# A change to a kernel

A Trainium2 kernel in raw Bass. Each change is traced through the code before it is run; then its result is given, and at the end why.

## The inputs

From the reference program:

~~~python
kernel_name = 'mk_vit_tower_cls_d2_tok_img768_r4_31c7b2'
~~~

The reference program's inputs, by name, type and shape:

~~~text
x: float32 [32, 3, 128, 128]
cls_tok: float32 [1, 1, 192]
L0_tok_a1_n1g: float32 [147]
L0_tok_a1_n1b: float32 [147]
L0_tok_a1_kqvw: float32 [147, 192]
L0_tok_a1_kqvb: float32 [192]
L0_tok_a1_projw: float32 [64, 64]
L0_tok_a1_projb: float32 [64]
L0_tok_a1_n2g: float32 [64]
L0_tok_a1_n2b: float32 [64]
L0_tok_a1_w1: float32 [64, 64]
L0_tok_a1_b1: float32 [64]
L0_tok_a1_w2: float32 [64, 64]
L0_tok_a1_b2: float32 [64]
L0_tok_a1_w: float32 [32, 64]
L0_tok_a2_n1g: float32 [576]
L0_tok_a2_n1b: float32 [576]
L0_tok_a2_kqvw: float32 [576, 192]
L0_tok_a2_kqvb: float32 [192]
L0_tok_a2_projw: float32 [64, 64]
L0_tok_a2_projb: float32 [64]
L0_tok_a2_n2g: float32 [64]
L0_tok_a2_n2b: float32 [64]
L0_tok_a2_w1: float32 [64, 64]
L0_tok_a2_b1: float32 [64]
L0_tok_a2_w2: float32 [64, 64]
L0_tok_a2_b2: float32 [64]
L0_tok_a2_w: float32 [32, 64]
L0_tok_proj_w: float32 [576, 192]
L0_tok_proj_b: float32 [192]
L0_attn_QW_w: float32 [192, 192]
L0_attn_QW_b: float32 [192]
L0_attn_KW_w: float32 [192, 192]
L0_attn_KW_b: float32 [192]
L0_attn_VW_w: float32 [192, 192]
L0_attn_VW_b: float32 [192]
L0_attn_OW_w: float32 [192, 192]
L0_attn_OW_b: float32 [192]
L0_ffn_ln1_g: float32 [192]
L0_ffn_ln1_b: float32 [192]
L0_ffn_qkv_w: float32 [576, 192]
L0_ffn_proj_w: float32 [192, 192]
L0_ffn_proj_b: float32 [192]
L0_ffn_ln2_g: float32 [192]
L0_ffn_ln2_b: float32 [192]
L0_ffn_gate_w: float32 [8, 192]
L0_ffn_gate_b: float32 [8]
L0_ffn_w1: float32 [8, 768, 192]
L0_ffn_b1: float32 [8, 768]
L0_ffn_w2: float32 [8, 192, 768]
L0_ffn_b2: float32 [8, 192]
L1_attn_A_w1: float32 [192, 384]
L1_attn_A_b1: float32 [384]
L1_attn_A_w2: float32 [384, 16]
L1_attn_A_b2: float32 [16]
L1_attn_B_w1: float32 [192, 384]
L1_attn_B_b1: float32 [384]
L1_attn_B_w2: float32 [384, 16]
L1_attn_B_b2: float32 [16]
L1_attn_C_w1: float32 [192, 384]
L1_attn_C_b1: float32 [384]
L1_attn_C_w2: float32 [384, 16]
L1_attn_C_b2: float32 [16]
L1_attn_d_w1: float32 [192, 192]
L1_attn_d_b1: float32 [192]
L1_attn_d_w2: float32 [192, 192]
L1_attn_d_b2: float32 [192]
L1_attn_D_param: float32 [192]
L1_attn_log_dt: float32 [192]
L1_ffn_Wg: float32 [8, 192]
L1_ffn_bg: float32 [8]
L1_ffn_W1: float32 [8, 469, 192]
L1_ffn_W2: float32 [8, 469, 192]
L1_ffn_W3: float32 [8, 192, 469]
~~~

## The kernel

This version passes the check below. Parts that the changes do not touch are left out, as marked.

~~~python
from contextlib import ExitStack
import concourse.bass as bass
from concourse import mybir
from concourse.alu_op_type import AluOpType as ALU
ACT = mybir.ActivationFunctionType
F32 = mybir.dt.float32
I32, U32 = mybir.dt.int32, mybir.dt.uint32
AX_X = mybir.AxisListType.X
PARTS = 128
BANK = 512
IMAGES, CHANNELS, SIDE = 32, 3, 128
EMB, FEATS = 64, 32
# ... lines 13 to 15 left out
def spread(ap, axis, n):
    shape = list(ap.shape)
    return ap.unsqueeze(axis).broadcast_to(shape[:axis] + [n] + shape[axis:])
def wait(eng, sem, n):
    if not isinstance(n, int) or n > 0:
        eng.wait_ge(sem, n)
class Stage:
    def __init__(self, nc, ctx, name):
        self.nc, self.ctx, self.name = nc, ctx, name
    def sbuf(self, name, shape, dtype=F32):
        return self.ctx.enter_context(self.nc.sbuf_tensor(f"{self.name}_{name}", shape, dtype))
    def psum(self):
        return self.ctx.enter_context(self.nc.psum_tensor(f"{self.name}_psum", [PARTS, 8 * BANK], F32))
    def sem(self, name):
        return self.nc.alloc_semaphore(name=f"{self.name}_{name}")
# ... lines 31 to 35 left out
class Later:
    KT = [(0, 128), (128, 128), (256, 128), (384, 128), (512, 65)]
    TAPS, DIM_IN = 9, 576
    def __init__(self, nc, ctx, src, w, pw, pb):
        self.nc, self.src, self.w, self.pw, self.pb = nc, src, w, pw, pb
        st = Stage(nc, ctx, "a2w")
# ... lines 42 to 48 left out
        self.mask = st.sbuf("mask", [PARTS, 4])
# ... lines 50 to 58 left out
        self.s_clear, self.s_w, self.s_raw, self.s_brow, self.s_gain, self.s_turn, self.s_wt, self.s_feat = (
            st.sem(n) for n in ("clear", "w", "raw", "brow", "gain", "turn", "wt", "feat"))
        self.s_x = [st.sem(f"x{p}") for p in range(2)]
# ... lines 62 to 172 left out
def patches(nc, name, image, rows_c, dst, w, later):
    quads, tiles, steps = 2, 8, IMAGES
    KERN, MAIN, REM, SLOT = 147, 126, 21, 32
# ... lines 176 to 181 left out
    with ExitStack() as ctx:
        st = Stage(nc, ctx, name)
        ps = st.psum()
# ... lines 185 to 194 left out
        X = [st.sbuf(f"X{p}", [PARTS, 21, 35]) for p in range(2)]
# ... lines 196 to 201 left out
        mask = st.sbuf("mask", [PARTS, 4])
# ... lines 203 to 207 left out
        s = {n: st.sem(n) for n in names}
# ... lines 209 to 231 left out
        def scale(pool, i, p):
# ... lines 233 to 236 left out
            nc.gpsimd.tensor_tensor(R[:, :, 1:1 + REM].rearrange("p t (a b) -> p t a b", b=7), windows(p, 18, 3),
                                    spread(spread(rstd[:], 2, 3), 3, 7), ALU.mult).then_inc(s["tail"], 1)
            wait(pool, s["tm0"], i)
            wait(pool, s["tm1"], i)
            nc.gpsimd.tensor_tensor(H[:].rearrange("p t (a b) -> p t a b", b=7), windows(p, 0, 18),
                                    spread(spread(rstd[:], 2, 18), 3, 7), ALU.mult).then_inc(s["norm"], 1)
        def copy(eng, i, p):
            eng.dma_start(dram(rows_c, i * IMG + 2 * LINE, [(SIDE, CHANNELS), (LINE, SIDE), (1, SIDE)]),
                          dram(image, i * (CHANNELS * SIDE * SIDE), [(SIDE * SIDE, CHANNELS), (SIDE, SIDE), (1, SIDE)])).then_inc(s["copied%d" % p], 16)
# ... lines 246 to 253 left out
        with ExitStack() as ctx2:
            s2 = Stage(nc, ctx2, name + "_prep")
            s_w, s_v, s_id, s_small, s_clear, s_mask, s_raw, s_gain, s_mean, s_wide, s_kq, s_kqs, s_feat, s_wb, s_b1, s_row, s_gb, s_pad = (
                s2.sem(n) for n in ("w", "v", "id", "small", "clear", "mask", "raw", "gain", "mean", "wide", "kq", "kqs", "feat", "wb", "b1", "row", "gb", "pad"))
# ... lines 258 to 306 left out
            def _(act):
                copy(act, 0, 0)
                act.wait_ge(s["edge"], 1)
                for end in (0, SIDE + 2):
                    act.dma_start(dram(rows_c, end * LINE, [(IMG, IMAGES), (1, 2 * LINE)]), zeros[:]).then_inc(s_pad, 16)
# ... lines 312 to 317 left out
            def _(pool):
# ... lines 319 to 334 left out
                nc.gpsimd.memset(mask[:], 1.0).then_inc(s["ones"], 1)
# ... lines 336 to 344 left out
            def _(dve):
# ... lines 346 to 365 left out
                nc.vector.tensor_copy(gbp[:, MAIN:].rearrange("p (r s) -> p r s", s=SLOT)[:, :, 1:1 + REM].rearrange("p r (c x) -> p r c x", c=CHANNELS),
                                      spread(taken[:, 6], 1, 4)).then_inc(s_wide, 1)
# ... lines 368 to 374 left out
                nc.vector.tensor_scalar(W[0:MAIN, 0:3 * EMB], W[0:MAIN, 0:3 * EMB], gbm[0:MAIN, 0:1], None, ALU.mult).then_inc(s_gain, 1)
# ... lines 376 to 382 left out
                nc.vector.tensor_tensor(W[0:MAIN, 0:3 * EMB], W[0:MAIN, 0:3 * EMB], ps[0:MAIN, BANK:BANK + 3 * EMB], ALU.add).then_inc(s_gain, 1)
# ... lines 384 to 399 left out
            def _(pe):
                pe.wait_ge(s_id, 2)
                pe.wait_ge(s_wide, 4)
                nc.tensor.transpose(ps[0:MAIN, 2 * BANK + FEATS:2 * BANK + FEATS + 2], gbp[:, 0:MAIN], ident[0:2, 0:2]).then_inc(s_kq, 1)
                nc.tensor.transpose(ps[:, 2 * BANK + FEATS + 2:2 * BANK + FEATS + 4], gbp[:, MAIN:], ident[0:2, 0:2]).then_inc(s_kq, 1)
# ... lines 405 to 414 left out
                nc.tensor.matmul(main, Call[0:SLOT, 0:MAIN], Wrem[0:SLOT, 0:3 * EMB], start=False, stop=True).then_inc(s_mean, 1)
# ... lines 416 to 418 left out
                nc.tensor.transpose(ps[:, 3 * BANK:3 * BANK + MAIN], W[0:MAIN, 0:2 * EMB], ident[0:MAIN, 0:MAIN]).then_inc(s_kq, 1)
# ... lines 420 to 475 left out
        def _(sp):
            pic = 33 * 33 * EMB
            def border():
                sp.wait_ge(s["zero"], 1)
                sp.dma_start(dram(dst, 0, [(pic, IMAGES), (1, 33 * EMB)]), BDz[:]).then_inc(s["border"], 16)
# ... lines 481 to 509 left out
        def _(pool):
            def body(t, p):
# ... lines 512 to 514 left out
                if live(l):
# ... lines 516 to 519 left out
                    nc.gpsimd.tensor_tensor(yb[:], y[:], spread(b2[:], 1, tiles), ALU.add).then_inc(s["yb"], 1)
# ... lines 521 to 524 left out
        def _(dve):
# ... lines 526 to 528 left out
            nc.vector.tensor_copy(same[:], spread(one[:], 1, 4)).then_inc(s["same"], 1)
            def exponent(i, q):
# ... lines 531 to 536 left out
                nc.vector.tensor_tensor(z[:, :, tl, :].rearrange("p a t f -> p t a f"), KQ[q][:, :, 3 * EMB:COLS].rearrange("p t (a f) -> p t a f", a=2),
                                        spread(xd[:, tl, :], 3, FEATS), ALU.subtract).then_inc(s["z%d" % q], 1)
            def keep_kp(i):
                dve.wait_ge(s["kp"], i + 1)
                wait(dve, s["num"], 2 * i)
                nc.vector.tensor_tensor(BD[:], spread(KP, 1, 4), spread(mask[:], 2, EMB + 1), ALU.mult).then_inc(s["kps"], 1)
            def attend(i, p):
# ... lines 544 to 551 left out
                for b in range(2):
                    nc.vector.tensor_tensor(y[:, 4 * b:4 * b + 4, :], NUM[b][:, :, 0:EMB], spread(rden[:, b, :], 2, EMB), ALU.mult).then_inc(s["ymul"], 1)
# ... lines 554 to 564 left out
            def normalise2(i):
                dve.wait_ge(s["rstd2"], i + 1)
                wait(dve, s["yt"], i)
                nc.vector.tensor_tensor(yn[:], y[:], spread(rstd2[:], 2, EMB), ALU.mult).then_inc(s["norm2"], 1)
# ... lines 569 to 596 left out
        def _(act):
# ... lines 598 to 610 left out
            def body(t, p):
# ... lines 612 to 637 left out
                if live(t):
                    for q in range(quads):
                        act.wait_ge(s["tm%d" % q], t + 1)
                        wait(act, s["kq%d" % q], t)
                        nc.scalar.copy(hT[0:MAIN, q, :], ps[0:MAIN, q * BANK:(q + 1) * BANK]).then_inc(s["th%d" % q], 1)
# ... lines 643 to 652 left out
        def _(pe):
# ... lines 654 to 662 left out
            def turn_main(i, q):
# ... lines 664 to 668 left out
                for j in range(4):
                    last = nc.tensor.transpose(ps[0:MAIN, q * BANK + PARTS * j:q * BANK + PARTS * j + PARTS], H[:, 4 * q + j, :], ident[:])
# ... lines 671 to 676 left out
            def add_mains(i, tiles_):
                for q, j in tiles_:
                    last = nc.tensor.matmul(KQ[q][:, j, :], hT[0:MAIN, q, PARTS * j:PARTS * j + PARTS], W[0:MAIN, :], start=False, stop=True)
# ... lines 680 to 778 left out
DIM, SEQ, HALF = 192, 65, 96
TOKENS = IMAGES * SEQ
TILE, NTILE = 104, 20
def tokens(nc, later, dst, h0, cls, rows, known, ahead):
    tiles, steps, width = 4, IMAGES // 2, 577
# ... lines 784 to 789 left out
    with ExitStack() as ctx:
        st = Stage(nc, ctx, "a2")
        ps = st.psum()
        ident, W, PW, projw1, w1, w2, b1, b2 = later.ident, later.W, later.PW, later.projw1, later.w1, later.w2, later.b1, later.b2
        projb, mask, mhalf, epst, X = later.projb, later.mask, later.mhalf, later.epst, later.X
# ... lines 795 to 821 left out
        s = {n: st.sem(n) for n in names}
# ... lines 823 to 836 left out
        def _(sp):
# ... lines 838 to 866 left out
            sp.dma_start(dram(dst, 0, [(PIC, IMAGES), (1, 17 * EMB)]), later.BDz[0:IMAGES, 0:17 * EMB]).then_inc(s["border"], 16)
            sp.dma_start(dram(dst, 17 * EMB, [(PIC, IMAGES), (17 * EMB, 16), (1, EMB)]),
                         later.BDz[0:IMAGES, 0:16 * EMB].rearrange("p (a b) -> p a b", b=EMB)).then_inc(s["border"], 16)
            sp.dma_start(dram(h0, 0, [(SEQ * DIM, IMAGES), (1, DIM)]), dram(cls, 0, [(0, IMAGES), (1, DIM)])).then_inc(s["cls"], 16)
# ... lines 871 to 885 left out
        def _(pool):
# ... lines 887 to 905 left out
            def bias_v(i):
                pool.wait_ge(s["v"], i + 1)
                wait(pool, s["y"], i)
                nc.gpsimd.tensor_tensor(vp[:], v1[:, :, 0:EMB], spread(projb[:], 1, tiles), ALU.add).then_inc(s["vp"], 1)
            def bias_y(i):
                pool.wait_ge(s["y"], i + 1)
                wait(pool, s["fin"], i)
                nc.gpsimd.tensor_tensor(yb[:], y[:], spread(b2[:], 1, tiles), ALU.add).then_inc(s["yb"], 1)
# ... lines 914 to 922 left out
        def _(dve):
# ... lines 924 to 947 left out
            def exponent(i):
# ... lines 949 to 953 left out
                nc.vector.tensor_tensor(z[:].rearrange("p a t f -> p t a f"), KQ[:, :, 3 * EMB:COLS].rearrange("p t (a f) -> p t a f", a=2),
                                        spread(xd[:], 3, FEATS), ALU.subtract).then_inc(s["z"], 1)
            def keep_kp(i):
                dve.wait_ge(s["kp"], i + 1)
                wait(dve, s["num"], i)
                nc.vector.tensor_tensor(BD[:], spread(KP, 1, 4), spread(mask[:], 2, EMB + 1), ALU.mult).then_inc(s["bd"], 1)
            def attend(i):
# ... lines 961 to 967 left out
                nc.vector.tensor_tensor(y[:], NUM[:, :, 0:EMB], spread(rden[:], 2, EMB), ALU.mult).then_inc(s["ymul"], 1)
# ... lines 969 to 1035 left out
        def _(act):
# ... lines 1037 to 1057 left out
            def keep_kv(i):
                act.wait_ge(s["kv"], i + 1)
                wait(act, s["kp"], i)
                nc.scalar.copy(kvT[:].rearrange("p (i r) f -> p i r f", i=2), spread(KV.rearrange("p (i f) -> p i f", f=FEATS), 2, 2)).then_inc(s["kvs"], 1)
# ... lines 1062 to 1269 left out
HEADS = 12
class AttentionWeights:
    def __init__(self, nc, ctx, name, w, second):
        st = Stage(nc, ctx, name)
# ... lines 1274 to 1278 left out
        self.s_w = st.sem("w")
# ... lines 1280 to 1302 left out
def attention(nc, name, raw, rows, known, stats, w, wts, second, fetch=None, ahead=None):
    HG = 6
    with ExitStack() as ctx:
        st = Stage(nc, ctx, name)
        ident = st.sbuf("ident", [PARTS, PARTS])
        WO = st.sbuf("WO", [HALF + 1, 2, DIM])
        mask = st.sbuf("mask", [HALF, HG])
        qT = st.sbuf("qT", [HALF, 2, TOKENS])
        kT = st.sbuf("kT", [HALF, 2, TOKENS])
        own = st.sbuf("own", [HALF, 2])
# ... lines 1313 to 1318 stand in the diff
            xT = s2.sbuf("xT", [PARTS, 2, TOKENS])
            xn = s2.sbuf("xn", [TILE, NTILE, DIM])
            norm = NormedColumns(nc, s2, ps, None, rows, xT, ident, xn, raw=raw, known=known, halves=False)
            W = s2.sbuf("W", [PARTS, 2, 3 * PARTS + DIM])
            raw, bq, lnb, g = wts.raw, wts.bq, wts.lnb, wts.g
            rawo = s2.sbuf("rawo", [HALF, 2, DIM])
            vb = s2.sbuf("vb", [SEQ, DIM]) if second else wts.vb
            lnbs = s2.sbuf("lnbs", [PARTS, 2, SEQ]) if second else None
# ... lines 1327 to 1332 stand in the diff
            def made(b):
                if b < 2:
                    return ps[:, (WB + b) * BANK:(WB + b) * BANK + COLS]
                return ps[:, (WB + 2) * BANK:(WB + 4) * BANK].rearrange("p (h c) -> p h c", h=2)[:, :, 0:PART]
            def kept(to, b):
# ... lines 1338 to 1345 left out
            def _(pool):
                norm.constants(pool)
                nc.gpsimd.memset(mask[:], 1.0).then_inc(s_mask, 1)
                pool.wait_ge(s_mask, 1)
                nc.gpsimd.affine_select(out=mask[:], in_=mask[:], compare_op=ALU.is_ge, fill=0.0, base=0,
                                        pattern=[[-16, HG]], channel_multiplier=1).then_inc(s_mask, 1)
                pool.wait_ge(s_mask, 2)
                nc.gpsimd.affine_select(out=mask[:], in_=mask[:], compare_op=ALU.is_ge, fill=0.0, base=15,
                                        pattern=[[16, HG]], channel_multiplier=-1).then_inc(s_mask, 1)
# ... lines 1355 to 1358 left out
                for c in range(NCH):
                    pool.wait_ge(s_e, 3 * (c + 1))
                    pool.wait_ge(s_f, 3 * (c + 1))
                    at = slice(COLS * c, COLS * c + COLS)
                    for e in range(2):
                        nc.gpsimd.tensor_scalar(kown[:, :, e, at], kT[:, :, at], own[:, e:e + 1], None, ALU.mult)
            @block.tensor
            def _(pe):
# ... lines 1367 to 1393 left out
                def queries_and_keys(chunk):
# ... lines 1395 to 1397 left out
                    wait(pe, s_e, 3 * c)
# ... lines 1399 to 1415 left out
                for n in range(IMAGES // GROUP):
                    if n == 1:
                        pe.wait_ge(s_e, 3 * NCH)
                        pe.wait_ge(s_f, 3 * NCH)
                    wait(pe, s_vs, 4 * (n - 1))
                    for kb in (1, 0):
                        for i in range(GROUP):
                            k, h, x = i // 4, i % 2, (i % 4) // 2
                            bank = 4 * (n % 2) + 2 * k + h
                            rows_ = slice(EMB * h, EMB * h + EMB) if kb else slice(0, PARTS)
                            at = SEQ * (GROUP * n + i)
                            last = nc.tensor.matmul(ps[0:SEQ, bank * BANK + DIM * x:bank * BANK + DIM * x + DIM], xT[rows_, kb, at:at + SEQ],
# ... lines 1428 to 1433 stand in the diff
                if second:
                    nc.scalar.copy(lnbs[:, 0, :], lnb[:, 0:1].broadcast_to([PARTS, SEQ])).then_inc(s_c, 1)
                    nc.scalar.copy(lnbs[0:EMB, 1, :], lnb[0:EMB, 1:2].broadcast_to([EMB, SEQ])).then_inc(s_c, 1)
                act.wait_ge(s_t, 1)
                turned = ps[:, WB * BANK:(WB + 2) * BANK].rearrange("p (b k c) -> p b k c", k=2, c=PARTS)
# ... lines 1439 to 1453 left out
                    nc.scalar.copy(bq[:], ps[:, 0:3]).then_inc(s_g, 1)
                    nc.scalar.copy(vb[:], ps[0:SEQ, 3 * BANK:3 * BANK + DIM]).then_inc(s_g, 1)
                def last_keys(c):
                    for b in range(3):
                        act.wait_ge(s_qk, 3 * c + b + 1)
# ... lines 1459 to 1464 stand in the diff
                    dve.wait_ge(s_mask, 3)
                    for e in range(2):
                        nc.vector.reduce_sum(own[:, e:e + 1], mask[:, e::2], axis=AX_X).then_inc(s_own, 1)
                norm.normalise(dve, owners)
                wts.arrived(dve)
                if second:
                    dve.wait_ge(s_g, 4)
                for c in range(NCH):
                    for b, to in enumerate((qT[:, 0], qT[:, 1], kT[:, 0])):
                        dve.wait_ge(s_qk, 3 * c + b + 1)
# ... lines 1475 to 1480 stand in the diff
                        bank = 2 * (n % 4) + h
                        nc.vector.tensor_tensor(v[:, 4 * n + h:4 * n + 4:2, :], ps[0:SEQ, bank * BANK:bank * BANK + 2 * DIM].rearrange("p (x c) -> p x c", x=2),
                                                spread(vb[:], 1, 2), ALU.add).then_inc(s_vs, 1)
        with ExitStack() as ctx2:
            s2 = Stage(nc, ctx2, name + "_images")
            ps = s2.psum()
            PAIRS, MAIN, SLOTS = IMAGES // 2, SEQ - 1, HEADS
            LATE = IMAGES * SLOTS // PARTS
            mx = s2.sbuf("mx", [PARTS, SLOTS])
            sums = s2.sbuf("sums", [PARTS, SLOTS])
            rs = [s2.sbuf(f"rs{p}", [PARTS, SLOTS]) for p in range(2)]
            S = [s2.sbuf(f"S{p}", [PARTS, SLOTS, SEQ]) for p in range(2)]
            E = [s2.sbuf(f"E{p}", [PARTS, SLOTS, SEQ]) for p in range(2)]
# ... lines 1494 to 1506 stand in the diff
            bL = ps[0:SEQ, 6 * BANK:6 * BANK + IMAGES * SLOTS]
            bR = ps[:, 7 * BANK:7 * BANK + LATE * SEQ].rearrange("p (b k) -> p b k", k=SEQ)
            block = ctx2.enter_context(nc.Block())
            if ahead:
                @block.sync
# ... lines 1512 to 1514 left out
            def _(pool):
                for t in range(PAIRS + 3):
                    n, m = t - 2, t - 3
                    if 0 <= m < PAIRS:
                        pool.wait_ge(s["lT"], 1)
                        wait(pool, s["av"], m - 1)
                        nc.gpsimd.tensor_copy(pT[m % 2][:, :, :, MAIN], lateP[:, 2 * m * SLOTS:2 * (m + 1) * SLOTS].rearrange("p (n s) -> p s n", n=2)).then_inc(s["late"], 1)
                    if 0 <= n < PAIRS:
                        pool.wait_ge(s["rs"], n + 1)
                        wait(pool, s["pt"], 3 * (n - 1))
# ... lines 1525 to 1532 stand in the diff
                        dve.wait_ge(s["exp"], n + 1)
                        wait(dve, s["rs"], n)
                        nc.vector.reduce_sum(sums[:], E[n % 2][:], axis=AX_X).then_inc(s["sum"], 1)
                        dve.wait_ge(s["sum"], n + 1)
                        wait(dve, s["p"], n - 1)
# ... lines 1538 to 1543 left out
                    if t < PAIRS:
# ... lines 1545 to 1548 left out
                        nc.vector.tensor_tensor(S[t % 2][:].rearrange("p (j x) k -> p j x k", j=3), bS,
                                                spread(mx[:].rearrange("p (j x) -> p j x", j=3), 3, SEQ), ALU.subtract).then_inc(s["sub"], 1)
                    if t == 1:
                        dve.wait_ge(s["lrow"], 1)
                        nc.vector.reduce_max(lmx[:], bR, axis=AX_X).then_inc(s["lmx"], 1)
                        dve.wait_ge(s["lmx"], 1)
                        nc.vector.tensor_tensor(lS[:], bR, spread(lmx[:], 2, SEQ), ALU.subtract).then_inc(s["lsub"], 1)
                    if t == 2:
                        dve.wait_ge(s["lexp"], 1)
                        nc.vector.reduce_sum(lsum[:], lE[:], axis=AX_X).then_inc(s["lsum"], 1)
                        dve.wait_ge(s["lsum"], 1)
                        nc.vector.reciprocal(lrs[:], lsum[:]).then_inc(s["lrs"], 1)
                        dve.wait_ge(s["lrs"], 1)
                        nc.vector.tensor_tensor(lE[:], lE[:], spread(lrs[:], 2, SEQ), ALU.mult).then_inc(s["lp"], 1)
            @block.scalar
            def _(act):
                for t in range(PAIRS + 4):
                    n, m = t - 3, t - 4
                    if 0 <= n < PAIRS:
                        wait(act, s["av"], n - 1)
                        for b in range(3):
                            act.wait_ge(s["pt"], 3 * n + b + 1)
                            nc.scalar.copy(pT[n % 2][:, 4 * b:4 * b + 4, :, 0:MAIN],
                                           ps[0:SEQ, (3 + b) * BANK:(4 + b) * BANK].rearrange("p (s n q) -> p s n q", n=2, q=MAIN)).then_inc(s["pts"], 1)
                    if 0 <= m < PAIRS:
                        act.wait_ge(s["av"], m + 1)
                        wait(act, s["sel"], m)
                        nc.scalar.activation(odd[:], bA[:, :, :, 1, :], ACT.Copy, scale=own[:, 1:2]).then_inc(s["odd"], 1)
                    if t < PAIRS:
                        act.wait_ge(s["sub"], t + 1)
# ... lines 1579 to 1587 stand in the diff
                    if t == 2:
                        act.wait_ge(s["lback"], 1)
                        nc.scalar.copy(lateP[:], bL).then_inc(s["lT"], 1)
            @block.tensor
            def _(pe):
                for t in range(PAIRS + 4):
                    n, m = t - 3, t - 4
                    if t < PAIRS:
                        wait(pe, s["sub"], t)
                        for g in range(2):
                            for i in range(2):
                                at = SEQ * (2 * t + i)
                                for j in range(3):
                                    c = j * BANK + 2 * SEQ * g
                                    last = nc.tensor.matmul(ps[MAIN * i:MAIN * i + MAIN, c:c + 2 * SEQ].rearrange("p (e k) -> p e k", e=2),
# ... lines 1603 to 1617 stand in the diff
                    if t == 2:
                        pe.wait_ge(s["lp"], 1)
                        for b in range(LATE):
                            last = nc.tensor.transpose(bL[:, PARTS * b:PARTS * b + PARTS], lE[:, b, :], ident[:])
                        last.then_inc(s["lback"], 1)
# ... lines 1623 to 1639 left out
        with ExitStack() as ctx2:
            s2 = Stage(nc, ctx2, name + "_last")
            ps = s2.psum()
            s_pr, s_res = s2.sem("pr"), s2.sem("res")
# ... lines 1644 to 1663 left out
class NormedColumns:
# ... lines 1665 to 1668 left out
    def __init__(self, nc, st, ps, src, rows, xT, ident, xn, affine=None, raw=None, known=None, halves=True):
        self.nc, self.ps, self.src, self.rows, self.xT, self.ident, self.xn = nc, ps, src, rows, xT, ident, xn
# ... lines 1671 to 1678 left out
        self.loaded, self.gains, self.ident_done, self.consts, self.stat, self.moment, self.root, self.normed, self.in_psum, self.turned = (
            st.sem("norm_" + n) for n in ("loaded", "gains", "ident", "consts", "stat", "moment", "root", "normed", "in_psum", "turned"))
# ... lines 1681 to 1702 left out
    def normalise(self, dve, meanwhile=None):
# ... lines 1704 to 1719 left out
        for n, (a, b) in enumerate(self.PIECES):
            dve.wait_ge(self.root, n + 1)
            for i in range(a, b):
                nc.vector.tensor_scalar(self.xn[:, i, :], frm[:, i, :], tmp[:, 0, i:i + 1], self.rstd[:, i:i + 1], ALU.subtract, ALU.mult).then_inc(self.normed, 1)
# ... lines 1724 to 1727 left out
    def turn(self, pe, then=None):
        for n in range(self.COPIES):
            g, kb = n // 2, n % 2
            wait(pe, self.turned, n - self.BANKS + 1)
            for j in range(self.PER):
# ... lines 1733 to 1735 left out
                if self.halves:
                    last = self.nc.tensor.transpose(self.ps[0:HALF, c:c + TILE], self.xn[:, tile, HALF * kb:HALF * kb + HALF], self.ident[0:TILE, 0:TILE])
                elif kb == 0:
                    last = self.nc.tensor.transpose(self.ps[:, c:c + TILE], self.xn[:, tile, 0:PARTS], self.ident[0:TILE, 0:TILE])
                else:
                    last = self.nc.tensor.transpose(self.ps[0:EMB, c:c + TILE], self.xn[:, tile, PARTS:DIM], self.ident[0:TILE, 0:TILE])
# ... lines 1742 to 1746 left out
    def copy(self, act, then=None):
        if self.affine:
            act.wait_ge(self.gains, 64)
        for n in range(self.COPIES):
            g, kb = n // 2, n % 2
            act.wait_ge(self.in_psum, n + 1)
            rows = HALF if self.halves else EMB if kb else PARTS
            out = self.xT[0:rows, kb, self.PER * TILE * g:self.PER * TILE * (g + 1)]
            got = self.ps[0:rows, (1 + n % self.BANKS) * BANK:(1 + n % self.BANKS) * BANK + self.PER * TILE]
            if self.affine:
                self.nc.scalar.activation(out, got, ACT.Identity, scale=self.gb[:, 0, kb:kb + 1], bias=self.gb[:, 1, kb:kb + 1]).then_inc(self.turned, 1)
            else:
                last = self.nc.scalar.copy(out, got)
                if kb and not self.halves:
                    last = self.nc.scalar.copy(self.xT[EMB:PARTS, kb, self.PER * TILE * g:self.PER * TILE * (g + 1)], got)
                last.then_inc(self.turned, 1)
            if then and kb == 1 and g >= 1:
                then(g - 1)
        if then:
            then(self.COPIES // 2 - 1)
def state_space(nc, name, rows, score, ys, known, stats, gains, bandc, w, fetch):
    GROUP = 4 * SEQ
    groups = TOKENS // GROUP
    NL1 = 11
    SPAN = SEQ + 1
    COLS = IMAGES * SPAN
    HCOLS = COLS // 2
    NCH = DIM // 8
    UNITS = 2 * NCH
# ... lines 1776 to 1781 left out
    with ExitStack() as ctx:
        st = Stage(nc, ctx, name)
        ident = st.sbuf("ident", [PARTS, PARTS])
        ST = st.sbuf("ST", [HALF + STATE, 2, COLS])
        EW = st.sbuf("EW", [HALF + STATE, NCH, PARTS])
# ... lines 1787 to 1792 left out
        s_rep = [st.sem(f"rep{h}") for h in range(2)]
        s_band = [st.sem(f"band{h}") for h in range(2)]
        s_gw = [[st.sem(f"gw{h}{kb}") for kb in range(2)] for h in range(2)]
# ... lines 1796 to 1804 left out
        with ExitStack() as ctx2:
# ... lines 1806 to 1817 left out
            hid = [s2.sbuf(f"hid{p}", [PARTS, NL1, GROUP]) for p in range(2)]
            wide = s2.sbuf("wide", [TILE, 2, TOKENS])
            ratio = wide[0:HALF]
            xn = s2.sbuf("xn", [TILE, NTILE, DIM])
            ps = s2.psum()
            norm = NormedColumns(nc, s2, ps, None, rows, xT, ident, xn, known=known)
            PER, PIECES = norm.PER, NTILE // norm.PER
            Yg = [t[:].rearrange("p k c -> p (k c)")[:, 0:NTILE * DIM].rearrange("p (i d) -> p i d", d=DIM) for t in (yT, wide)]
            s_ga = [[s2.sem(f"ga{k}{q}") for q in range(PIECES)] for k in range(len(score))]
            s_sum, s_stat, s_row = s2.sem("sum"), s2.sem("stat"), s2.sem("row")
            s_w, s_l1, s_act, s_l2, s_e2, s_dt, s_edge, s_one, s_dtr, s_sel, s_exp, s_cl, s_ln, s_gain, s_skip = (
                s2.sem(n) for n in ("w", "l1", "act", "l2", "e2", "dt", "edge", "one", "dtr", "sel", "exp", "cl", "ln", "gain", "skip"))
# ... lines 1830 to 1832 left out
            def columns_of(g):
                return 2 * ((GROUP * (g + 1) - 1) // (PER * TILE) + 1)
# ... lines 1835 to 1855 left out
            def _(pool):
# ... lines 1857 to 1872 left out
                for kb in range(2):
                    hot = EW[0:HALF, NCH // 2 * kb:NCH // 2 * (kb + 1), :].rearrange("p j (n r) -> p j n r", r=8)
                    nc.gpsimd.affine_select(out=hot, in_=hot, compare_op=ALU.not_equal, fill=-1.0, base=0,
                                            pattern=[[-8, NCH // 2], [0, STATE], [-1, 8]], channel_multiplier=1).then_inc(s_one, 1)
            @block.vector
            def _(dve):
# ... lines 1879 to 1889 left out
                def normalise(q):
                    dve.wait_ge(norm.root, q + 1)
                    for i in range(PER * q, PER * q + PER):
                        nc.vector.tensor_scalar(xn[:, i, :], rows[:, i, :], norm.tmp[:, 0, i:i + 1], norm.rstd[:, i:i + 1], ALU.subtract, ALU.mult).then_inc(norm.normed, 1)
# ... lines 1894 to 1909 left out
                nc.vector.tensor_tensor(EW[HALF:HALF + STATE, :, :].rearrange("p j (n r) -> p j n r", r=8),
                                        spread(dtr[HALF:HALF + STATE, :].rearrange("p (j r) -> p j r", r=8), 2, STATE),
                                        spread(spread(ident[HALF:HALF + STATE, HALF:HALF + STATE], 1, NCH), 3, 8), ALU.mult).then_inc(s_dtr, 1)
                dve.wait_ge(norm.in_psum, norm.COPIES)
                dve.wait_ge(s_w, 16 * NW)
                nc.vector.tensor_tensor(xn[:], xn[:], spread(Db[:], 1, NTILE), ALU.mult).then_inc(s_skip, 1)
                dve.wait_ge(s_skip, 1)
                nc.vector.tensor_tensor(rows[:], rows[:], xn[:], ALU.add).then_inc(s_skip, 1)
# ... lines 1918 to 1932 left out
            def _(pe):
                def turn(n):
                    q, kb = n // 2, n % 2
                    wait(pe, norm.turned, n)
                    for j in range(PER):
                        tile = PER * q + j
                        pe.wait_ge(norm.normed, tile + 1)
                        last = nc.tensor.transpose(turned(n)[:, TILE * j:TILE * j + TILE], xn[:, tile, HALF * kb:HALF * kb + HALF], ident[0:TILE, 0:TILE])
# ... lines 1941 to 1946 left out
                def layer2(g):
                    pe.wait_ge(s_act, NL1 * (g + 1))
                    wait(pe, s_e2, NB2 * g)
                    for k in range(3):
                        for i, (_, slot, ft) in enumerate(slots):
                            last = nc.tensor.matmul(ps[32 * slot:32 * slot + STATE, 4 * BANK:4 * BANK + GROUP], W2[:, i, k, :], hid[g % 2][:, ft + k, :],
# ... lines 1953 to 1955 left out
                    for mb in range(2):
                        for kb in range(2):
                            last = nc.tensor.matmul(ps[0:HALF, (5 + mb) * BANK:(5 + mb) * BANK + GROUP], W2d[:, kb, HALF * mb:HALF * mb + HALF],
                                                    hid[g % 2][0:HALF, 9 + kb, :], start=(kb == 0), stop=(kb == 1))
                        last.then_inc(s_l2, 1)
                for g in range(groups):
                    pe.wait_ge(norm.turned, columns_of(g))
                    for ft in range(NL1):
# ... lines 1964 to 1968 left out
                        for kb in range(2):
                            k = HALF + kb
                            last = nc.tensor.matmul(ps[0:rows_, (n % 4) * BANK:(n % 4) * BANK + GROUP], W1[0:k, kb, c0:c0 + rows_],
                                                    xT[0:k, kb, GROUP * g:GROUP * g + GROUP], start=(kb == 0), stop=(kb == 1))
# ... lines 1973 to 1977 left out
            def _(act):
# ... lines 1979 to 2003 left out
                def evacuate2(g):
# ... lines 2005 to 2007 left out
                    for i, (_, slot, _) in enumerate(slots):
                        p = slice(32 * slot, 32 * slot + STATE)
                        got = ps[p, 4 * BANK:4 * BANK + GROUP].rearrange("p (i c) -> p i c", c=SEQ)
                        if i < 2:
                            nc.scalar.activation(here(BC[p, :]), got, ACT.Identity, bias=b2[p, 0:1]).then_inc(s_e2, 1)
                        else:
                            nc.scalar.activation(ST[p].rearrange("p k (i c) -> p k i c", c=SPAN)[:, :, 4 * g:4 * g + 4, 1:SPAN], spread(got, 1, 2),
                                                 ACT.Abs, bias=b2[p, 0:1]).then_inc(s_e2, 1)
                    for mb in range(2):
                        act.wait_ge(s_l2, NL2 * g + 4 + mb)
                        nc.scalar.activation(ratio[:, mb, GROUP * g:GROUP * (g + 1)], ps[0:HALF, (5 + mb) * BANK:(5 + mb) * BANK + GROUP], ACT.Identity,
                                             bias=b2d[:, mb:mb + 1]).then_inc(s_e2, 1)
                for g in range(groups):
                    for ft in range(NL1):
# ... lines 2022 to 2028 left out
                        nc.scalar.activation(hid[g % 2][0:rows_, ft, :], ps[0:rows_, (n % 4) * BANK:(n % 4) * BANK + GROUP],
# ... lines 2030 to 2041 left out
        with ExitStack() as ctx2:
# ... lines 2043 to 2045 left out
            X = [s2.sbuf(f"X{p}", [PARTS, HCOLS]) for p in range(2)]
# ... lines 2047 to 2049 left out
            s_gr = [s2.sem(f"gr{p}") for p in range(NEWEST)]
            s_e, s_coef, s_x, s_scan, s_prod, s_acc, s_ev, s_lay, s_ld = (
                s2.sem(n) for n in ("e", "coef", "x", "scan", "prod", "acc", "ev", "lay", "ld"))
            E = [ps[:, 3 * p * BANK:3 * p * BANK + HCOLS] for p in range(2)]
            Y = [ps[:, (6 + p) * BANK:(6 + p) * BANK + QUAD] for p in range(2)]
            def unit(n):
                h, j = divmod(n, NCH)
# ... lines 2057 to 2059 left out
            def _(sp):
                def lay_out(e):
                    h, q = divmod(e, NCH // 4)
# ... lines 2063 to 2066 left out
                for n in range(UNITS):
                    h, j, _ = unit(n)
                    if j % (NCH // 2) == 0:
                        sp.wait_ge(s_gw[h][j // (NCH // 2)], 16)
# ... lines 2071 to 2107 left out
            def _(act):
# ... lines 2109 to 2111 left out
                for n in range(UNITS):
                    act.wait_ge(s_e, n + 1)
# ... lines 2114 to 2118 left out
            def _(pe):
                def exponents(n):
                    h, j, _ = unit(n)
                    wait(pe, s_scan, n - 1)
                    for a in range(0, HCOLS, BANK):
                        b = min(a + BANK, HCOLS)
                        last = nc.tensor.matmul(E[n % 2][:, a:b], EW[:, j, :], ST[:, j // (NCH // 2), HCOLS * h + a:HCOLS * h + b], start=True, stop=True)
                    last.then_inc(s_e, 1)
# ... lines 2127 to 2139 left out
        with ExitStack() as ctx2:
            s2 = Stage(nc, ctx2, name + "_last")
            ps = s2.psum()
            s_t, s_res = s2.sem("t"), s2.sem("res")
# ... lines 2144 to 2164 left out
class RawExperts:
    def __init__(self, nc, ctx, name, w, gated, depth):
        st = Stage(nc, ctx, name)
# ... lines 2168 to 2174 left out
        self.s_in = [st.sem(f"in{p}") for p in range(depth)]
# ... lines 2176 to 2187 left out
def experts(nc, name, rows, base, h_out, known, score, xs, ys, w, gated, early):
# ... lines 2189 to 2197 left out
    with ExitStack() as ctx:
        st = Stage(nc, ctx, name)
# ... lines 2200 to 2209 left out
        with ExitStack() as ctx2:
            s2 = Stage(nc, ctx2, name + "_route")
            xT = s2.sbuf("xT", [TILE, 2, TOKENS])
            xn = s2.sbuf("xn", [TILE, NTILE, DIM])
            ps = s2.psum()
            norm = NormedColumns(nc, s2, ps, None, rows, xT, ident, xn, None if gated else (w["lng"], w["lnb"]), known=known)
# ... lines 2216 to 2254 left out
            s_g, s_keep, s_zero, s_gt, s_gts, s_lg, s_cst, s_v, s_oh, s_rank, s_slot, s_exp, s_inv, s_up = (
                s2.sem(n) for n in ("g", "keep", "zero", "gt", "gts", "lg", "cst", "v", "oh", "rank", "slot", "exp", "inv", "up"))
            parts1 = 2 if gated else 1
            s_b, s_t, s_e, s_gate = s2.sem("b"), s2.sem("t"), s2.sem("e"), s2.sem("gate")
# ... lines 2259 to 2272 left out
            def _(sp):
# ... lines 2274 to 2288 left out
                sp.dma_start(dram(xs, XW, [(XW, TILE), (TILE * XW, NTILE), (1, DIM)]), xn[:]).then_inc(s_keep, 16)
# ... lines 2290 to 2315 left out
            def _(pe):
                def body(e):
                    early.arrived(pe, e)
                    for n, (kind, a, kb, ts) in enumerate(jobs):
                        wait(pe, s_e, njobs * e + n - (nbanks - 1))
# ... lines 2321 to 2369 left out
            def _(dve):
# ... lines 2371 to 2397 left out
                for k in range(slots):
                    link(nc.vector.reduce_max(best[k][:], L[:], axis=AX_X))
                    link(nc.vector.tensor_tensor(key[:], L[:], spread(best[k][:], 2, EXPERTS), ALU.is_equal))
                    link(nc.vector.tensor_tensor(key[:], key[:], spread(order[:], 1, NTILE), ALU.mult))
                    link(nc.vector.reduce_max(top[:], key[:], axis=AX_X))
                    link(nc.vector.tensor_tensor(OH[k][:], key[:], spread(top[:], 2, EXPERTS), ALU.is_equal))
# ... lines 2404 to 2415 left out
                link(nc.vector.tensor_tensor(over[:], spread(incl[:, :, NTILE - 1], 2, NTH), spread(thr[:], 1, EXPERTS), ALU.is_gt))
# ... lines 2417 to 2423 left out
                for k in range(slots):
# ... lines 2425 to 2433 left out
                    nc.vector.tensor_tensor(inlane[k], spread(low[:], 2, PARTS), spread(lane[:], 1, NTILE), ALU.is_equal).then_inc(s_slot, 1)
# ... lines 2435 to 2454 left out
            def _(act):
                def body(e):
                    for n, (kind, a, kb, ts) in enumerate(jobs):
                        act.wait_ge(s_t, njobs * e + n + 1)
                        b = (3 + n % nbanks) * BANK
                        if kind == 1:
                            c0 = a * hidden + ts[0][0]
                            k = sum(x[1] for x in ts)
                            if gated and kb:
                                nc.scalar.copy(W1r[EMB * a:EMB * a + EMB, e, 0:k], ps[0:EMB, b:b + k]).then_inc(s_e, 1)
                            elif gated:
                                nc.scalar.copy(W1[:, e, c0:c0 + k], ps[:, b:b + k]).then_inc(s_e, 1)
                            elif kb:
                                p0 = EMB * (ts[0][0] // third)
                                nc.scalar.copy(W1[p0:p0 + EMB, e, hidden:BIAS], ps[0:EMB, b:b + k]).then_inc(s_e, 1)
                            else:
                                nc.scalar.copy(W1[:, e, c0:c0 + k], ps[:, b:b + k]).then_inc(s_e, 1)
                        else:
                            k = ts[0][1]
                            nc.scalar.copy(W2[0:k, a, e, :], ps[0:k, b:b + DIM]).then_inc(s_e, 1)
# ... lines 2475 to 2484 left out
        with ExitStack() as ctx2:
# ... lines 2486 to 2488 left out
            X = [s2.sbuf(f"X{p}", [PARTS, XW]) for p in range(RING)]
# ... lines 2490 to 2496 left out
            s_in = [s2.sem(f"in{p}") for p in range(RING)]
            s_mine = [s2.sem(f"mine{p}") for p in range(RING)]
            s_out = [s2.sem(f"out{p}") for p in range(2)]
            s_gb, s_xt, s_xts, s_xu, s_l1, s_g1, s_g2, s_gt, s_gts, s_l2, s_y = (
                s2.sem(n) for n in ("gb", "xt", "xts", "xu", "l1", "g1", "g2", "gt", "gts", "l2", "y"))
# ... lines 2502 to 2801 left out
~~~

## The check

Each version is built for the chip and then run in the instruction-level simulator with its race detector on. The run must end, and the outputs must be finite and agree with the reference within bounds. A version can fail by a data race, a semaphore race, a deadlock, NaN or inf, wrong values, a read of memory that it has not written, or a refusal by the build. The simulator fills memory that was never written with NaN and refuses most reads of bytes that still belong to an earlier tile.

## Change 1, to the kernel above

~~~diff
--- before.py
+++ after.py
@@ -1313,6 +1313,7 @@
         kown = st.sbuf("kown", [HALF, 2, 2, TOKENS])
         oT = st.sbuf("oT", [HALF + 1, 2, TOKENS])
         v = st.sbuf("v", [SEQ, IMAGES, DIM])
+        lateS = st.sbuf("lateS", [SEQ, IMAGES * HEADS])
         with ExitStack() as ctx2:
             s2 = Stage(nc, ctx2, name + "_prep")
             ps = s2.psum()
@@ -1327,6 +1328,9 @@
             s_w, s_mask, s_own, s_t, s_ts, s_c, s_g, s_qk, s_e, s_f, s_v, s_vs = (
                 s2.sem(n) for n in ("w", "mask", "own", "t", "ts", "c", "g", "qk", "e", "f", "v", "vs"))
             COLS, NCH, WB, VAT = 416, 5, 4, 3 * PARTS
+            lateq = xn[0:HALF].rearrange("p i d -> p (i d)")[:, 0:2 * IMAGES * HG].rearrange("p (g i e) -> p g i e", g=2, i=IMAGES)
+            bL = ps[0:SEQ, 0:IMAGES * HEADS]
+            s_lq, s_lsc = s2.sem("lq"), s2.sem("lsc")
             PART = COLS // 2
             GROUP = 8
             block = ctx2.enter_context(nc.Block())
@@ -1428,6 +1432,13 @@
                                                     W[rows_, kb, VAT:VAT + DIM], start=(kb == 1 and x == 0), stop=(kb == 0 and x == 1), skip_group_check=True)
                             if kb == 0 and i % 4 == 3:
                                 last.then_inc(s_v, 2)
+                pe.wait_ge(s_lq, 1)
+                pe.wait_ge(s_vs, 4 * (IMAGES // GROUP - 1))
+                for i in range(IMAGES):
+                    for g in range(2):
+                        last = nc.tensor.matmul(bL.rearrange("p (i j g e) -> p i g j e", i=IMAGES, j=3, g=2)[:, i, g, :, :], kT[:, g, SEQ * i:SEQ * i + SEQ],
+                                                lateq[:, g, i, :].rearrange("p (j e) -> p j e", j=3), start=True, stop=True)
+                last.then_inc(s_lsc, 1)
             @block.scalar
             def _(act):
                 wts.arrived(act)
@@ -1459,6 +1470,8 @@
                         nc.scalar.activation(kept(kT[32 * b:32 * b + 32, 1, COLS * c:COLS * c + COLS], b), made(b)[HALF:PARTS], ACT.Identity,
                                              bias=bq[HALF:PARTS, b:b + 1]).then_inc(s_f, 1)
                 norm.copy(act, last_keys)
+                act.wait_ge(s_lsc, 1)
+                nc.scalar.copy(lateS[:], bL)
             @block.vector
             def _(dve):
                 def owners():
@@ -1475,6 +1488,9 @@
                         nc.vector.tensor_scalar(kept(to[:, COLS * c:COLS * c + COLS], b), made(b)[0:HALF], bq[0:HALF, b:b + 1], None, ALU.add).then_inc(s_e, 1)
                     if second:
                         norm.keep(dve, norm.PER * c, norm.PER * (c + 1))
+                dve.wait_ge(s_e, 3 * NCH)
+                last = qT[:].rearrange("p g (i s) -> p g i s", s=SEQ)[:, :, :, SEQ - 1]
+                nc.vector.tensor_tensor(lateq, spread(last, 3, HG), spread(spread(mask[:], 1, IMAGES), 1, 2), ALU.mult).then_inc(s_lq, 1)
                 for n in range(IMAGES // 4):
                     dve.wait_ge(s_v, 2 * (n + 1))
                     for h in range(2):
@@ -1494,13 +1510,11 @@
             P = [s2.sbuf(f"P{p}", [PARTS, SLOTS, SEQ]) for p in range(2)]
             pT = [s2.sbuf(f"pT{p}", [SEQ, SLOTS, 2, SEQ]) for p in range(2)]
             odd = s2.sbuf("odd", [HALF, 2, 2, SEQ])
-            lateq = s2.sbuf("lateq", [HALF, 2, IMAGES, HG])
-            lateS = s2.sbuf("lateS", [SEQ, IMAGES * SLOTS])
             lmx, lsum, lrs = (s2.sbuf(n, [PARTS, LATE]) for n in ("lmx", "lsum", "lrs"))
             lS, lE = (s2.sbuf(n, [PARTS, LATE, SEQ]) for n in ("lS", "lE"))
             lateP = s2.sbuf("lateP", [SEQ, IMAGES * SLOTS])
             names = ("sc", "mx", "sub", "exp", "sum", "rs", "p", "pt", "pts", "late", "av", "odd", "sel",
-                     "lq", "lsc", "lcol", "lrow", "lmx", "lsub", "lexp", "lsum", "lrs", "lp", "lback", "lT")
+                     "lrow", "lmx", "lsub", "lexp", "lsum", "lrs", "lp", "lback", "lT")
             s = {n: s2.sem(n) for n in names}
             bS = ps[:, 0:3 * BANK].rearrange("p (j c) -> p j c", j=3)[:, :, 0:4 * SEQ].rearrange("p j (x k) -> p j x k", k=SEQ)
             bA = ps[0:HALF, 6 * BANK:8 * BANK].rearrange("p (n c) -> p n c", n=2)[:, :, 0:4 * SEQ].rearrange("p n (g e q) -> p n g e q", g=2, e=2)
@@ -1525,8 +1539,6 @@
                         nc.gpsimd.tensor_tensor(P[n % 2][:], E[n % 2][:], spread(rs[n % 2][:], 2, SEQ), ALU.mult).then_inc(s["p"], 1)
             @block.vector
             def _(dve):
-                last = qT[:].rearrange("p g (i s) -> p g i s", s=SEQ)[:, :, :, MAIN]
-                nc.vector.tensor_tensor(lateq[:], spread(last, 3, HG), spread(spread(mask[:], 1, IMAGES), 1, 2), ALU.mult).then_inc(s["lq"], 1)
                 for t in range(PAIRS + 5):
                     n, m = t - 2, t - 5
                     if 0 <= n < PAIRS:
@@ -1579,9 +1591,6 @@
                         wait(act, s["p"], t - 1)
                         wait(act, s["sum"], t - 1)
                         nc.scalar.activation(E[t % 2][:], S[t % 2][:], ACT.Exp, scale=0.25).then_inc(s["exp"], 1)
-                    if t == 0:
-                        act.wait_ge(s["lsc"], 1)
-                        nc.scalar.copy(lateS[:], bL).then_inc(s["lcol"], 1)
                     if t == 1:
                         act.wait_ge(s["lsub"], 1)
                         nc.scalar.activation(lE[:], lS[:], ACT.Exp, scale=0.25).then_inc(s["lexp"], 1)
@@ -1603,15 +1612,7 @@
                                                             qT[32 * j:32 * j + 32, g, at:at + MAIN], kown[32 * j:32 * j + 32, g, :, at:at + SEQ],
                                                             start=True, stop=True)
                         last.then_inc(s["sc"], 1)
-                    if t == 0:
-                        pe.wait_ge(s["lq"], 1)
-                        for i in range(IMAGES):
-                            for g in range(2):
-                                last = nc.tensor.matmul(bL.rearrange("p (i j g e) -> p i g j e", i=IMAGES, j=3, g=2)[:, i, g, :, :], kT[:, g, SEQ * i:SEQ * i + SEQ],
-                                                        lateq[:, g, i, :].rearrange("p (j e) -> p j e", j=3), start=True, stop=True)
-                        last.then_inc(s["lsc"], 1)
                     if t == 1:
-                        pe.wait_ge(s["lcol"], 1)
                         for b in range(LATE):
                             last = nc.tensor.transpose(bR[:, b, :], lateS[:, PARTS * b:PARTS * b + PARTS], ident[0:SEQ, 0:SEQ])
                         last.then_inc(s["lrow"], 1)
~~~

### Trace

1. The hunks, in order.
   - Persistent `lateS` [65, 384] is added beside `v`.
   - Prep gains `lateq`, a view of `xn` over partitions 0-95 and the first 384 floats; `bL` in PSUM bank 0, columns 0-383; and semaphores `s_lq`, `s_lsc`.
   - Prep PE: 64 late-score matmuls into `bL`, after the value groups.
   - Prep ACT: copies `bL` to `lateS`, after `norm.copy`.
   - Prep DVE: builds `lateq` from `qT` and `mask`, before the value evacuation.
   - Images: buffers `lateq` and `lateS` go, with semaphores `lq`, `lsc`, `lcol`; so do the DVE product, the ACT copy and the PE block of t = 0, and the PE `lcol` wait of t = 1.

2. Space. `lateS` adds 384*4 = 1536 bytes per partition to the prep and last stages. In images it was already present, and `lateq` (1536 bytes) is gone there. Prep's visible part: `ident` 512, `WO` 1536, `mask` 24, `qT` 16640, `kT` 16640, `own` 8, `kown` 33280, `oT` 16640, `v` 24576, `lateS` 1536, `xT` 16640, `xn` 15360, `W` 4608, `rawo` 1536, and up to 1288 for `vb` and `lnbs`: about 150.8 kB of about 208 KiB. What the callers hold (rows, raw, weights fetched ahead) is left out, so the total cannot be formed. Semaphores: two added, three removed.

3. Shapes. `xn[0:HALF]` is [96, 20, 192], flattened to 3840; 0:384 splits as g=2, i=32, e=6. `last` is `qT` [96,2,2080] viewed with s=65 and taken at 64, giving [96,2,32]; spread on axis 3 gives [96,2,32,6]. The mask [96,6] spreads to [96,32,6], then [96,2,32,6]. The shapes agree. Both SBUF inputs start at partition 0, so the mixed-quadrant hazard does not arise. `lateq` is already an access pattern, and no use adds a needless call.

4. Does the `lateq` write destroy `xn` still needed by the transposes? DVE issues it after `dve.wait_ge(s_e, 3 * NCH)`, which is 15. The printed increment occurs three times in each of five chunks: 15, so the wait is reachable. The fifteenth follows `dve.wait_ge(s_qk, 15)`. Chunk 4 covers columns 1664-2079, the end of `xT`, and those values come from the last transposes through `in_psum` and the ACT copies. The Trainium skill states that matmuls start and complete in program order, so all reads of `xn` are behind that increment. The wait of `queries_and_keys` on `turned` is in left-out lines, but the fifteenth product needs all of those columns.

5. Does `norm.keep` still use `xn`? Its body is left out. It takes `dve`, so its operations are on the queue that writes `lateq`. Floats 0-383 are tiles 0 and 1, handled by the first `keep` call (chunk 0), which lies before chunks 1 to 4. The `s_e` wait is passed only after later DVE operations, so that early read has finished. A reader of `xn` on another engine would have to be in unseen lines.

6. Are the sources of `lateq` complete? All ten `qT` writes are DVE operations inside the fifteen of `s_e`, so the completion wait supplies the same-engine read-after-write fence that the Trainium skill demands for VectorE. `mask` has three Pool increments, and `owners` begins with `dve.wait_ge(s_mask, 3)`, run through `norm.normalise(dve, owners)` earlier on DVE. Both are written.

7. Are the sources of the late matmuls complete? `lateq` is covered by `pe.wait_ge(s_lq, 1)`. `kT[:, 0]` comes from `s_e` and `kT[:, 1]` from ACT under `s_f`; PE waited for 15 of each at n = 1. The stationary is [96,65], the moving operand [96,3,2], the output [65,3,2], all fp32 in one bank, as operands of the former block were.

8. Bank 0 against the value products. PE groups: n=0 banks 0-3, n=1 banks 4-7, n=2 banks 0-3, n=3 banks 4-7. DVE trips use `2 * (n % 4) + h`: trip 0 banks 0,1; trip 3 banks 6,7; trip 4 banks 0,1; trip 5 banks 2,3; trips 6 and 7 banks 4-7. After trip 5 `s_vs` is 2*6 = 12, and the new wait is 4*(4-1) = 12. The last bank 0 read is increment 9. So PE writes bank 0 while DVE may read only banks 4-7, and no collision follows. An older ACT access, `nc.scalar.copy(bq[:], ps[:, 0:3])`, increments `s_g`, and DVE waits for `s_g` in the branch printed; it also precedes ACT's `s_f` work, which PE awaited.

9. Accumulation state. The value group in bank 0 starts at kb=1, x=0 and stops at kb=0, x=1, with `skip_group_check=True`. The late matmuls have `start=True, stop=True` without the skip. Could a group count as open there? The bank's last value matmul, i=2 at kb=0, carries `stop=True`. A check kept by column range might see columns 0-191 started and never stopped; how that check keeps its books is not shown. On the chip each late matmul clears bits and overwrites its own six columns, and earlier results keep their data because only bits are cleared. Values are right, and `start=True` overwrites.

10. Deadlock. DVE's `lateq` depends on the q/k products, which PE issues before values, and on its own increments. PE at n=2 needs `s_vs` 4 and at n=3 needs 8; DVE passes `lateq` and evacuates trips 0-3 from groups 0 and 1. `s_v` gains 4 per group, so trip 5 needs 12, given after group 2. PE's wait for 12 is met. ACT waits for `s_lsc` after `last_keys(4)`, so no `s_f` increment stands behind it. No cycle.

11. ACT copy to images. `nc.scalar.copy(lateS[:], bL)` has no increment. The reader is the PE transpose at t = 1 in a different Block, after the prep stack closes. Is the end of a Block a completion point? Pool's `kown` writes in prep carry no increment either and are read by PE in images, so the kernel's data flow relies on that point; the ACT copy meets it alike. The next stage's write of bank 0 (`bS`) is separated from the ACT read by the same point.

12. Removed waits. `lcol` ordered the ACT copy before the transposes and ACT's read of bank 6 before later writes. Bank 6 now gets its first images write at t = 2, after `lp`; `bR` in bank 7 gets its first at t = 1. `av` traffic in banks 6,7 starts at t = 4. The former block's writes and ACT read of bank 6 vanish together, so nothing there loses an order. No remaining line names `lq`, `lsc` or `lcol` in the printed images code. `lateS` is in the outer scope and keeps its column order: i, j, g, e in both forms.

13. Weighing. The riskiest access is PE writing bank 0 beside the value evacuation, closed by `pe.wait_ge(s_vs, 4 * (IMAGES // GROUP - 1))`. Next is `lateq` over `xn`, closed by the 15 of `s_e`. What remains open is the unseen space total (+1536 bytes) and the group bookkeeping. Neither shows a fault in printed lines, so the forecast is a pass.

Verdict before the run: it passes the check (chance of passing: 86 in 100).

### Result

The version passed the check. It also gave the right result on a Trainium2 chip.

## Why change 1 passed

A near version failed with a data race:

~~~text
RaceCondition: Single-core race (core 0)
READ(at_qT) without proper synchronization with prior op WRITE(at_qT) which is DVE instruction #2234, but this READ is only synchronized with DVE instructions through #2233.
Prior Instruction I-7407 : DVE TensorScalarPtr wait:S[at_prep_qk]>=13 out=[dt.float32@at_qT_set+1664:[[4160, 96], [1, 416]]] in=[dt.float32@at_prep_psum_set+2048:[[4096, 96], [1, 416]], dt.float32@atw_bq_set:[[3, 96], [1, 1]]] op0=AluOpType.add reverse0=False op1=AluOpType.bypass reverse1=False apply_transpose=False is_tensor_scalar_addr=False is_scalar_tensor_tensor=False is_tensor_tensor_scan=False negate_second_output=False  update:S[at_prep_e]++1
[cut]
~~~

From that version to this one:

~~~diff
--- before.py
+++ after.py
@@ -1489,4 +1489,5 @@
                     if second:
                         norm.keep(dve, norm.PER * c, norm.PER * (c + 1))
+                dve.wait_ge(s_e, 3 * NCH)
                 last = qT[:].rearrange("p g (i s) -> p g i s", s=SEQ)[:, :, :, SEQ - 1]
                 nc.vector.tensor_tensor(lateq, spread(last, 3, HG), spread(spread(mask[:], 1, IMAGES), 1, 2), ALU.mult).then_inc(s_lq, 1)
~~~

The tightest place is the new read of `qT` on DVE. The late-query product takes `[:, :, :, SEQ - 1]` of `qT`, and DVE itself writes that tensor just before, in the chunk loop ending `.then_inc(s_e, 1)`. One queue does not make that safe: the Trainium skill (the VectorE page) says the DRAIN does not make a same-engine read-after-write safe and that a semaphore does. `dve.wait_ge(s_e, 3 * NCH)` supplies it: three increments in each of five chunks give 15, so the product starts only after all ten `qT` writes are complete.

The near version lacks exactly that line. Its message names the prior write I-7407, a DVE `TensorScalarPtr` into `at_qT` from column 1664, 416 wide, waiting for `at_prep_qk` >= 13. That is chunk 4, b = 0 (3*4 + 0 + 1 = 13). The READ was synchronized only through DVE #2233, the write being #2234. The reader's own id is cut off, but the added wait stands directly before the product reading `qT`, so that product is the likely reader.

In the kernel before the change the product stood in the images Block, beyond the end of the prep Block, which separated it from those writes. The `lateq` write over `xn` does not hang on that line: the chunk loop's last `dve.wait_ge(s_qk, 3 * c + b + 1)`, for 15, stands earlier on the same queue in both versions and already puts the write behind the last q/k products, hence behind the transposes feeding them.

The trace in hindsight. The forecast was right. Step 6 decided it: it names the completion wait as the fence for `qT`, the line the near version lacks. Step 13 ranked bank 0 first, though the near run failed on `qT`. The pass settles, for this build and run, the space total left open in step 2 and the group bookkeeping of step 9, and the unincremented `lateS` copy of step 11 raised no race. Steps 2, 4 and 5 rested partly on left-out lines (callers' buffers, the `turned` wait, the body of `keep`), and step 11 on what the end of a Block orders.

To carry over. When a product moves from a later Block into the one where its own VectorE queue writes its source, check for a wait on the last write's completion increment, and count that increment over the whole loop.
